# A change to a kernel

A Trainium2 kernel in Tile. Each change is traced through the code before it is run; then its result is given, and at the end why.

## The inputs

From the reference program:

~~~python
kernel_name = 'mk_cond_resid_d2_seqx_r8_4ef627'
~~~

The reference program's inputs, by name, type and shape:

~~~text
x: float32 [64, 32, 512]
itok_B_0_15: int32 [64]
itok_Bx16_0_63: int32 [64, 16]
itok_B_207_1644: int32 [64]
L0_cond_weights: float32 [16, 32, 32]
L1_cond_Wq: float32 [4096, 512]
L1_cond_Wk: float32 [1024, 512]
L1_cond_Wv: float32 [1024, 512]
L1_cond_Wo: float32 [512, 4096]
L1_cond_q_norm_w: float32 [128]
L1_cond_k_norm_w: float32 [128]
L1_cond_k_cache: float32 [64, 32, 8, 128]
L1_cond_v_cache: float32 [64, 32, 8, 128]
~~~

## The kernel

This version passes the check below. Parts that the changes do not touch are left out, as marked.

~~~python
import math
from contextlib import ExitStack
import numpy as np
import concourse.bass as bass
import concourse.tile as tile
from concourse import mybir
from concourse.masks import make_identity
from concourse._compat import with_exitstack
F32 = mybir.dt.float32
I32 = mybir.dt.int32
AF = mybir.ActivationFunctionType
ALU = mybir.AluOpType
AX = mybir.AxisListType
PSUM = bass.MemoryType.PSUM
DRAM = bass.MemoryType.DRAM
P = 128
B, S, HID = 64, 32, 512
D, HQ, HK = 128, 32, 8
REP = HQ // HK
PAGES, PSIZE, NPP = 64, 32, 16
L = NPP * PSIZE
LK = L + S
NCOND = 16
BT = P // S
NT = B // BT
NHH = 2
GH = HK // NHH
QH = GH * REP
KC = HID // P
VC = L // P
THETA = 10000.0
EPS = 1e-6
SCALE = 1.0 / math.sqrt(D)
NEG = -1e30
PSLOT = P // PSIZE
TWO_PI = 2.0 * math.pi
C1 = 6.28125
C2 = float((np.float32(TWO_PI - C1).view(np.uint32) & np.uint32(0xFFFFF000)).view(np.float32))
C3 = TWO_PI - C1 - C2
ROUND = 12582912.0
PI_IN = 3.1415925
ZROW = PAGES * PSIZE
DIRECT = BT + 2
PARTS = 4
WARM = 24
TRIG = 2
DEN_LOW, DEN_HIGH = 1e-15, 1e15
@with_exitstack
def cond_resid_paged_attention_kernel(
    ctx: ExitStack,
    tc: tile.TileContext,
    x: bass.AP,
    cond: bass.AP,
    lens: bass.AP,
    lens_row: bass.AP,
    pages: bass.AP,
# ... lines 57 to 68 left out
):
    nc = tc.nc
    HD = D // 2
    const = ctx.enter_context(tc.tile_pool(name="const", bufs=1))
    dram = ctx.enter_context(tc.tile_pool(name="dram", bufs=1, space=DRAM))
# ... lines 74 to 77 left out
    cond_sb = const.tile([P, NT], I32, tag="cond", name="cond_sb")
    nc.sync.dma_start(cond_sb, cond)
    lens_sb = const.tile([P, NT], I32, tag="lens", name="lens_sb")
    nc.scalar.dma_start(lens_sb, lens)
    freq = const.tile([P, HD], F32, tag="freq", name="freq")
    nc.scalar.dma_start(freq, inv_freq.partition_broadcast(P))
    norm_w = {}
    for name, src in (("q", qn_w), ("k", kn_w)):
        norm_w[name] = const.tile([P, D], F32, tag=f"norm_{name}", name=f"norm_{name}")
        nc.scalar.dma_start(norm_w[name], src.partition_broadcast(P))
    pages_sb = const.tile([B, NPP], I32, tag="pages", name="pages_sb")
    nc.scalar.dma_start(pages_sb, pages)
    lens_all_i = const.tile([P, B], I32, tag="lens_all_i", name="lens_all_i")
    nc.scalar.dma_start(lens_all_i, lens_row.partition_broadcast(P))
    part_i = const.tile([P, 1], I32, tag="part_i", name="part_i")
    nc.gpsimd.iota(part_i, pattern=[[0, 1]], base=0, channel_multiplier=1)
    ident = const.tile([P, P], F32, tag="ident", name="ident")
    make_identity(nc, ident)
    row_i = const.tile([P, 1], I32, tag="row_i", name="row_i")
    nc.vector.tensor_scalar(row_i, part_i, S - 1, None, ALU.bitwise_and)
    row = const.tile([P, 1], F32, tag="row", name="row")
    nc.vector.tensor_copy(row, row_i)
    cond_idx = const.tile([P, NT], I32, tag="cond_idx", name="cond_idx")
    nc.vector.tensor_scalar(cond_idx, cond_sb, float(S), row, ALU.mult, ALU.add)
    part = const.tile([P, 1], F32, tag="part", name="part")
    nc.vector.tensor_copy(part, part_i)
    v_idx = const.tile([P, B, VC], I32, tag="v_idx", name="v_idx")
    valid = const.tile([P, DIRECT, VC], F32, tag="valid", name="valid")
    v_row = const.tile([P, DIRECT * VC], I32, tag="v_row", name="v_row")
    pos = const.tile([P, NT], F32, tag="pos", name="pos")
    lens_all = const.tile([P, B], F32, tag="lens_all", name="lens_all")
    cos = const.tile([P, NT, HD], F32, tag="cos", name="cos")
    sin = const.tile([P, NT, HD], F32, tag="sin", name="sin")
    half_pi = const.tile([P, 1], F32, tag="half_pi", name="half_pi")
    minus_half = const.tile([P, GH], F32, tag="minus_half", name="minus_half")
    table_one = const.tile([P, ZROW // P * GH], F32, tag="table_one", name="table_one")
    rden = const.tile([P, NHH * NT * BT, GH], F32, tag="rden", name="rden")
    key_no = {}
    def positions():
        nc.vector.memset(half_pi, math.pi / 2)
        nc.vector.memset(minus_half, -0.5)
        nc.vector.tensor_copy(pos, lens_sb)
        nc.vector.tensor_scalar(pos, pos, row, None, ALU.add)
    def angles(t0, tmp):
        t1 = t0 + TRIG
        n = TRIG * HD
        ang, turns, red = (tmp[:, i, :] for i in range(3))
        nc.vector.tensor_tensor(
            ang.rearrange("p (t f) -> p t f", f=HD),
            freq.unsqueeze(1).to_broadcast([P, TRIG, HD]),
            pos[:, t0:t1].unsqueeze(2).to_broadcast([P, TRIG, HD]),
            ALU.mult,
        )
        nc.vector.tensor_scalar(turns, ang, 1.0 / TWO_PI, ROUND, ALU.mult, ALU.add)
        nc.vector.tensor_scalar(turns, turns, ROUND, None, ALU.subtract)
        nc.vector.scalar_tensor_tensor(red, turns, -C1, ang, ALU.mult, ALU.add)
        nc.vector.scalar_tensor_tensor(red, turns, -C2, red, ALU.mult, ALU.add)
        nc.vector.scalar_tensor_tensor(red, turns, -C3, red, ALU.mult, ALU.add)
        nc.vector.tensor_scalar(red, red, PI_IN, -PI_IN, ALU.min, ALU.max)
        nc.scalar.activation(sin[:, t0:t1, :].rearrange("p t f -> p (t f)"), red, AF.Sin)
        nc.scalar.activation(turns, red, AF.Abs)
        nc.scalar.activation(
            cos[:, t0:t1, :].rearrange("p t f -> p (t f)"),
            turns,
            AF.Sin,
            bias=half_pi,
            scale=-1.0,
        )
    def keys_there(to, n):
        for c in range(VC):
            nc.vector.tensor_scalar(to[:, :, c], lens_all[:, 0:n], key_no[c], None, ALU.is_gt)
    def cached_rows(pages_at):
        row2 = const.tile([P, 1], F32, tag="row2", name="row2")
        nc.vector.tensor_scalar(row2, row, float(NHH), None, ALU.mult)
        nc.vector.tensor_scalar(
            v_row,
            pages_at[:, 0 : DIRECT * VC],
            float(PSIZE * NHH),
            row2,
            ALU.mult,
            ALU.add,
        )
        nc.vector.tensor_copy(lens_all, lens_all_i)
        for c in range(VC):
            key_no[c] = const.tile([P, 1], F32, tag=f"key{c}", name=f"key{c}")
            nc.vector.tensor_scalar_add(key_no[c], part, float(c * P))
        keys_there(valid, DIRECT)
    def table_rows(pages_at, there, at):
        keys_there(there.rearrange("p (b c) -> p b c", c=VC), B)
        past = const.tile([P, 1], F32, tag="past", name="past")
        nc.vector.tensor_scalar_add(past, row, -float(ZROW))
        nc.vector.tensor_scalar(at, pages_at, float(PSIZE), past, ALU.mult, ALU.add)
        nc.vector.tensor_tensor(at, at, there, ALU.mult)
        nc.vector.tensor_scalar_add(
            v_idx.rearrange("p b c -> p (b c)"), at, float(ZROW)
        )
    x1t_d = [
        dram.tile([P, KC * P], F32, tag=f"x1t_d{t}", name=f"x1t_d{t}") for t in range(NT)
    ]
    v_tab = [
        dram.tile([ZROW + 1, GH * (D + 1)], F32, tag=f"v_tab{hh}", name=f"v_tab{hh}")
        for hh in range(NHH)
    ]
    acc_d = [dram.tile([P, HID], F32, tag=f"acc_d{t}", name=f"acc_d{t}") for t in range(NT)]
    def run(exact):
        with ExitStack() as pools:
            steps_of(exact, pools)
    def steps_of(exact, pools):
        def pool(name, bufs, **kw):
            return pools.enter_context(
                tc.tile_pool(name=f"{name}_{int(exact)}", bufs=bufs, **kw)
            )
        wpool = pool("weights", 1)
        kv = pool("kv", 1 if exact else 2)
        act = pool("act", 2)
        work = pool("work", 2)
# ... lines 194 to 203 left out
        uid = f"x{int(exact)}"
        v_bufs = [
            wpool.tile([P, VC, GH, D + 1], F32, tag=f"v{i}", name=f"v{i}_{uid}")
            for i in range(2)
        ]
        vn_bufs = [
            wpool.tile([P, GH, D + 1], F32, tag=f"vn{i}", name=f"vn{i}_{uid}")
            for i in range(2)
        ]
        last = {}
        wt = {}
        def load_w(kind, hh, g=0):
            if kind == "q":
                src = wq[:, (hh * QH + g * REP) * D : (hh * QH + (g + 1) * REP) * D]
            elif kind == "o":
                src = wo[(hh * QH + g * REP) * D : (hh * QH + (g + 1) * REP) * D, :]
            else:
                src = (wk if kind == "k" else wv)[:, hh * GH * D : (hh + 1) * GH * D]
            t = wpool.tile(
                [P, 4, 512], F32, tag=f"w{kind}{g}", name=f"w{kind}{g}_{hh}_{uid}"
            )
            wt[kind, hh, g] = t
            if kind == "o" and not exact:
                src = src.rearrange("(h j p) e -> h p j e", h=REP, p=S)
                for h in range(REP):
                    nc.sync.dma_start(t[h * S : (h + 1) * S, :, :], src[h])
                return
            nc.sync.dma_start(t, src.rearrange("(c p) e -> p c e", p=P))
        def load_cond_weights(t):
            w_sel = work.tile([P, S], F32, tag="w_sel", name=f"w_sel_{t}_{uid}")
            nc.gpsimd.indirect_dma_start(
                out=w_sel,
                out_offset=None,
                in_=w_cond,
                in_offset=bass.IndirectOffsetOnAxis(ap=cond_idx[:, t : t + 1], axis=0),
            )
            return w_sel
        def load_x(t):
            xt = work.tile([P, HID], F32, tag="acc", name=f"xt_{t}_{uid}", bufs=3)
            nc.sync.dma_start(xt, x[t * P : (t + 1) * P, :])
            return xt, load_cond_weights(t)
        last_k = []
        def load_k(hh, b):
            k_raw = kv.tile([P, NPP, GH, PSIZE], F32, tag="k_t", name=f"k_t_{hh}_{b}_{uid}")
            with ExitStack() as order:
                if exact and last_k:
                    order.enter_context(tc.issue_after(last_k[0]))
                _, page = nc.values_load_multi_w_load_instructions(
                    pages_sb[b : b + 1, :],
                    engines=[mybir.EngineType.SP],
                    min_val=0,
                    max_val=PAGES - 1,
                    skip_runtime_bounds_check_because="a block table names pages of the cache",
                )
            for j in range(NPP):
                ins = nc.sync.dma_start(
                    k_raw[:, j, :, :].rearrange("p g r -> p (g r)"),
                    kt[hh, bass.ds(page[j], 1)].rearrange("o d e -> (o d) e"),
                )
            last_k[:] = [ins.ins]
            return k_raw
        def mask_v(b, c, raw, eng=None):
            v_t, ok = v_bufs[b % 2], valid[:, b, c : c + 1]
            if eng is nc.scalar:
                nc.scalar.activation(v_t[:, c, :, 0:D], raw, AF.Copy, scale=ok)
            else:
                nc.vector.tensor_scalar(v_t[:, c, :, 0:D], raw, ok, None, ALU.mult)
            nc.vector.tensor_copy(v_t[:, c, :, D], ok.to_broadcast([P, GH]))
        def load_v(hh, b):
            v_t = v_bufs[b % 2]
            if not exact and not hh and b < DIRECT:
                if b < BT:
                    own = wpool.tile([P, VC, GH, D], F32, tag=f"wo{b}", name=f"raw_{b}")
                for c in range(VC):
                    if b < BT:
                        raw = own[:, c, :, :]
                    else:
                        raw = work.tile([P, GH, D], F32, tag="raw", name=f"raw_{b}_{c}")
                    nc.gpsimd.indirect_dma_start(
                        out=raw.rearrange("p g d -> p (g d)"),
                        out_offset=None,
                        in_=vc,
                        in_offset=bass.IndirectOffsetOnAxis(
                            ap=v_row[:, b * VC + c : b * VC + c + 1], axis=0
                        ),
                    )
                    if b >= BT:
                        mask_v(b, c, raw)
                return v_t if b >= BT else (v_t, own)
            for c in range(VC):
                nc.gpsimd.indirect_dma_start(
                    out=v_t[:, c, :, :].rearrange("p g d -> p (g d)"),
                    out_offset=None,
                    in_=v_tab[hh],
                    in_offset=bass.IndirectOffsetOnAxis(ap=v_idx[:, b, c : c + 1], axis=0),
                )
            return v_t
        def table_ones(hh):
            nc.sync.dma_start(
                v_tab[hh][0:ZROW, :].rearrange("(p k) (g e) -> p k g e", p=P, g=GH)[
                    :, :, :, D : D + 1
                ],
                table_one.rearrange("p (k g e) -> p k g e", g=GH, e=1),
            )
        def table_part(hh, i):
            rows = slice(i * ZROW // PARTS, (i + 1) * ZROW // PARTS)
            nc.sync.dma_start(
                v_tab[hh][rows, :].rearrange("n (g e) -> n g e", g=GH)[:, :, 0:D],
                vc.rearrange("(n h) (g d) -> h n g d", h=NHH, g=GH)[hh, rows],
            )
        def zero_row(hh):
            zeros = work.tile([1, GH * (D + 1)], F32, tag="raw", name=f"zeros{hh}")
            nc.vector.memset(zeros, 0.0)
            nc.sync.dma_start(v_tab[hh][ZROW : ZROW + 1, :], zeros)
        class Step:
            def __init__(self, n):
                self.n, self.hh, self.t = n, n // NT, n % NT
                self.name = f"{n}_{uid}"
                self.qt = {}
        def x1_a(st, mix=True):
            nonlocal x_next
            t = st.t
            if st.hh:
                st.acc = work.tile([P, HID], F32, tag="acc", name=f"acc_{st.name}", bufs=3)
                nc.sync.dma_start(st.acc, acc_d[t])
                st.x1t = work.tile([P, KC, P], F32, tag="x1t", name=f"x1t_{st.name}", bufs=1)
                nc.sync.dma_start(st.x1t.rearrange("p c q -> p (c q)"), x1t_d[t])
                return
            st.acc, w_sel = x_next
            st.bd = bd = work.tile([P, P], F32, tag="bd", name=f"bd_{st.name}")
            nc.gpsimd.memset(bd, 0.0)
            for i in range(BT):
                blk = slice(i * S, (i + 1) * S)
                nc.vector.tensor_copy(bd[blk, blk], w_sel[blk, :])
            if mix:
                x1_c(st)
            if t + 1 < NT and exact:
                x_next = load_x(t + 1)
        def x1_c(st):
            pm = ps_p.tile([P, 512], F32, tag="pp", name=f"pmix_{st.name}")
            nc.tensor.matmul(pm, st.bd, st.acc, start=True, stop=True)
            nc.vector.tensor_tensor(st.acc, pm, st.acc, ALU.add)
        def x1_b(st):
            if st.hh:
                return
            pm = ps_p.tile([P, KC, P], F32, tag="pp", name=f"px1t_{st.name}")
            for c in range(KC):
                nc.tensor.transpose(pm[:, c, :], st.acc[:, c * P : (c + 1) * P], ident)
            st.x1t = work.tile([P, KC, P], F32, tag="x1t", name=f"x1t_{st.name}", bufs=1)
            nc.scalar.copy(st.x1t, pm)
            nc.sync.dma_start(x1t_d[st.t], st.x1t.rearrange("p c q -> p (c q)"))
        def rot_tables(st):
            st.rot = {}
            c, s = cos[:, st.t, :], sin[:, st.t, :]
            for name, w in norm_w.items():
                cw = work.tile(
                    [P, 2, HD],
                    F32,
                    tag=f"cw_{name}",
                    name=f"cw_{name}_{st.name}",
                    bufs=1,
                )
                sw = work.tile(
                    [P, 2, HD],
                    F32,
                    tag=f"sw_{name}",
                    name=f"sw_{name}_{st.name}",
                    bufs=1,
                )
                w1, w2 = w[:, 0:HD], w[:, HD:D]
                nc.gpsimd.tensor_tensor(cw[:, 0, :], w1, c, ALU.mult)
                nc.gpsimd.tensor_tensor(cw[:, 1, :], w2, c, ALU.mult)
                nc.vector.scalar_tensor_tensor(
                    sw[:, 0, :], w2, -1.0, s, ALU.mult, ALU.mult
                )
                nc.gpsimd.tensor_tensor(sw[:, 1, :], w1, s, ALU.mult)
                st.rot[name] = cw, sw
        def project(st, w, name):
            pp = ps_p.tile([P, 512], F32, tag="pp", name=name)
            for c in range(KC):
                nc.tensor.matmul(
                    pp, st.x1t[:, c, :], w[:, c, :], start=(c == 0), stop=(c == KC - 1)
                )
            return pp
        def norm_rope(st, pp, name, kind):
            cw, sw = st.rot[kind]
            p4 = pp.rearrange("p (h e f) -> p h e f", h=4, e=2)
            sq = work.tile([P, 4, D], F32, tag="w2", name=f"sq_{name}", bufs=1)
            nc.scalar.activation(
                sq.rearrange("p h d -> p (h d)"), pp, AF.Square, scale=1.0 / math.sqrt(D)
            )
            ms = small.tile([P, 4], F32, tag="ms", name=f"ms_{name}")
            nc.vector.tensor_reduce(ms, sq, AX.X, ALU.add)
            nc.vector.tensor_scalar_add(ms, ms, EPS)
            rs = small.tile([P, 4], F32, tag="rs", name=f"rs_{name}")
            last["pool"] = nc.gpsimd.tensor_tensor(rs, ms, minus_half, ALU.pow).ins
            r = work.tile([P, 4, 2, HD], F32, tag="w1", name=f"rope_{name}")
            u = work.tile([P, 4, 2, HD], F32, tag="w2", name=f"ropeu_{name}", bufs=1)
            nc.vector.tensor_tensor(
                r.rearrange("p h e f -> p h (e f)"),
                pp.rearrange("p (h d) -> p h d", h=4),
                cw.rearrange("p e f -> p (e f)").unsqueeze(1).to_broadcast([P, 4, D]),
                ALU.mult,
            )
            for e in range(2):
# ... lines 409 to 420 left out
        def transposed(rd, name):
            pt = ps_p.tile([P, 4, P], F32, tag="pp", name=f"pt_{name}")
            for h in range(4):
                nc.tensor.transpose(pt[:, h, :], rd[:, h, :], ident)
            return pt
        def k_a(st):
            if st.n > 1 or exact:
                rot_tables(st)
            name = f"k_{st.name}"
            pp = project(st, wt["k", st.hh, 0], f"pp_{name}")
            st.k_rope = norm_rope(st, pp, name, "k")
        def k_b(st):
            pt = transposed(st.k_rope, f"k_{st.name}")
            st.kn = act.tile([P, GH, P], F32, tag="kn", name=f"kn_{st.name}")
            nc.scalar.copy(st.kn, pt)
        def v_a(st):
            pp = project(st, wt["v", st.hh, 0], f"pp_v_{st.name}")
            st.vn = vn_bufs[st.n % 2]
            nc.scalar.copy(st.vn[:, :, 0:D], pp.rearrange("p (g d) -> p g d", g=GH))
        def q_a(st, g):
            name = f"q_{st.name}_{g}"
            pp = project(st, wt["q", st.hh, g], f"pp_{name}")
            st.qt[g] = norm_rope(st, pp, name, "q")
        def q_b(st, g):
            pt = transposed(st.qt[g], f"q_{st.name}_{g}")
            qt = act.tile([P, BT, REP, S], F32, tag=f"qt{g}", name=f"qt_{st.name}_{g}")
            nc.scalar.copy(
                qt.rearrange("p b h s -> p h b s"),
                pt.rearrange("p h (b s) -> p h b s", b=BT),
            )
            st.qt[g] = qt
        def out_proj(st):
            po = ps_p.tile([P, HID], F32, tag="pp", name=f"pout_{st.name}")
            for i in range(QH):
                nc.tensor.matmul(
                    po,
                    st.ot[:, i, :],
                    wt["o", st.hh, i // 4][:, i % 4, :],
                    start=(i == 0),
                    stop=(i == QH - 1),
                )
            nc.vector.tensor_tensor(st.acc, po, st.acc, ALU.add)
            if exact or st is steps[-1]:
                store(st)
        def store(st):
            nc.sync.dma_start(
                out[st.t * P : (st.t + 1) * P, :] if st.hh else acc_d[st.t], st.acc
            )
        def new_ot(st):
            st.ot = act.tile([P, QH, P], F32, tag="ot", name=f"ot_{st.name}", bufs=1)
        class Batch:
            def __init__(self, st, bt):
                self.st, self.bt = st, bt
                self.n = st.n * BT + bt
                self.name = f"{st.name}_{bt}"
                self.b = st.t * BT + bt
                self.k_raw = load_k(st.hh, self.b)
                self.k, self.pr = {}, {}
            def load_values(self):
                self.v_t = load_v(self.st.hh, self.b)
                if isinstance(self.v_t, tuple):
                    self.v_t, raw = self.v_t
                    for c in range(VC):
                        mask_v(self.b, c, raw[:, c, :, :])
        def queries(ba, g):
            return ba.st.qt[g][:, ba.bt].rearrange("p h s -> p (h s)")
        def head_keys(ba, g, eng=None):
            k = work.tile([P, NPP, PSIZE], F32, tag="kh", name=f"kh_{ba.name}_{g}", bufs=4)
            if eng is nc.scalar:
                nc.scalar.copy(k, ba.k_raw[:, :, g, :])
            else:
                last["dve"] = nc.vector.tensor_copy(k, ba.k_raw[:, :, g, :]).ins
            ba.k[g] = k.rearrange("p j r -> p (j r)")
        def scores(ba, g):
            ps = ps_s.tile([P, VC, P], F32, tag="ps", name=f"ps_{ba.name}_{g}")
            for c in range(VC):
                nc.tensor.matmul(
                    ps[:, c, :],
                    ba.k[g][:, c * P : (c + 1) * P],
                    queries(ba, g),
                    start=True,
                    stop=True,
                )
            pr = work.tile([P, VC, P], F32, tag="pr", name=f"pr_{ba.name}_{g}", bufs=3)
            last["act"] = nc.scalar.activation(pr, ps, AF.Exp, scale=SCALE).ins
            ba.pr[g] = pr
        def new_scores(st):
            ps = ps_p.tile([P, GH, P], F32, tag="pp", name=f"psn_{st.name}")
# ... lines 509 to 518 left out
            st.pn = work.tile([P, GH, P], F32, tag="pn", name=f"pn_{st.name}", bufs=1)
            nc.scalar.activation(st.pn, ps, AF.Exp, scale=SCALE)
        def new_values(st, g0):
            if g0 == 0:
                st.nv = work.tile(
                    [P, BT, GH, D + 1], F32, tag="nv", name=f"nv_{st.name}", bufs=1
                )
            pv = [
                ps_p.tile([P, 2, D + 1], F32, tag="pp", name=f"pnv_{st.name}_{g0}_{bt}")
                for bt in range(BT)
            ]
            for i in range(2):
                for bt in range(BT):
                    own = slice(bt * S, (bt + 1) * S)
                    nc.tensor.matmul(
                        pv[bt][:, i, :],
                        st.pn[own, g0 + i, :],
                        st.vn[own, g0 + i, :],
                        start=True,
                        stop=True,
                    )
            for bt in range(BT):
                nc.scalar.copy(st.nv[:, bt, g0 : g0 + 2, :], pv[bt])
        def values(ba, g):
            if g % 2 == 0:
                ba.po = ps_o.tile([P, 2, D + 1], F32, tag="po", name=f"po_{ba.name}_{g}")
            for c in range(VC):
                nc.tensor.matmul(
                    ba.po[:, g % 2, :],
                    ba.pr[g][:, c, :],
                    ba.v_t[:, c, g, :],
                    start=(c == 0),
                    stop=(c == VC - 1),
                )
            if g == 0:
                ba.o = work.tile([P, GH, D], F32, tag="o", name=f"o_{ba.name}", bufs=1)
            if g % 2:
                both = slice(g - 1, g + 1)
                t = ba.st.nv[:, ba.bt, both, :]
                nc.vector.tensor_tensor(t, ba.po, t, ALU.add)
                rd = rden[:, ba.n, both]
                nc.vector.reciprocal(rd, t[:, :, D])
                nc.vector.tensor_tensor(
                    ba.o[:, both, :],
                    t[:, :, 0:D],
                    rd.unsqueeze(2).to_broadcast([P, 2, D]),
                    ALU.mult,
                )
        def turn(ba):
            nc.vector.transpose(
                ba.st.ot[:, :, ba.bt * S : (ba.bt + 1) * S],
                ba.o.rearrange("p g (j d) -> p (g j) d", d=S),
            )
        def exact_batch(ba, key_no):
            st, bt = ba.st, ba.bt
            ba.load_values()
            vn_b = kv.tile([S, GH, D + 1], F32, tag="vn_b", name=f"vn_b_{ba.name}")
            nc.gpsimd.dma_start(vn_b, st.vn[bt * S : (bt + 1) * S, :, :])
            mask = kv.tile([P, LK], F32, tag="mask", name=f"mask_{ba.name}")
            nc.vector.tensor_scalar(
                mask, key_no, lens_all[:, ba.b : ba.b + 1], NEG, ALU.is_ge, ALU.mult
            )
            for g in range(GH):
                name = f"{ba.name}_{g}"
                q = queries(ba, g)
                ps = ps_s.tile([P, LK], F32, tag="ps", name=f"ps_{name}")
                nc.tensor.matmul(
                    ps[:, 0:L], q, ba.k_raw[:, :, g, :], start=True, stop=True
                )
                nc.tensor.matmul(
                    ps[:, L:LK],
                    q,
                    st.kn[:, g, bt * S : (bt + 1) * S],
                    start=True,
                    stop=True,
                )
                p = work.tile([P, LK], F32, tag="sm", name=f"sm_{name}")
                nm = small.tile([P, 1], F32, tag="nm", name=f"nm_{name}")
                nc.vector.tensor_tensor_reduce(
                    p, ps, mask, -SCALE, 3.0e38, ALU.add, ALU.min, nm
                )
                den = small.tile([P, 1], F32, tag="den", name=f"den_{name}")
                nc.scalar.activation(p, p, AF.Exp, bias=nm, scale=-1.0, accum_out=den)
                rd = small.tile([P, 1], F32, tag="rd", name=f"rd_{name}")
                nc.vector.reciprocal(rd, den)
                nc.vector.tensor_scalar(p, p, rd, None, ALU.mult)
                pt = ps_t.tile([P, VC, P], F32, tag="pt", name=f"ppt_{name}")
                for c in range(VC):
                    nc.tensor.transpose(pt[:, c, :], p[:, c * P : (c + 1) * P], ident)
                po = ps_o.tile([P, 2, P], F32, tag="po", name=f"po_{name}")
                nc.tensor.transpose(po[0:S, 1, :], p[:, L:LK], ident)
                pts = work.tile([P, VC + 1, P], F32, tag="pts", name=f"pts_{name}")
                nc.scalar.copy(pts[:, 0:VC, :], pt)
                nc.scalar.copy(pts[0:S, VC, :], po[0:S, 1, :])
                o = po[:, 0, :]
                for c in range(VC):
                    nc.tensor.matmul(
                        o, ba.v_t[:, c, g, 0:D], pts[:, c, :], start=(c == 0), stop=False
                    )
                nc.tensor.matmul(
                    o, vn_b[:, g, 0:D], pts[0:S, VC, :], start=False, stop=True
                )
                nc.vector.tensor_copy(
                    st.ot[:, g * REP : (g + 1) * REP, bt * S : (bt + 1) * S],
                    o.rearrange("p (h s) -> p h s", h=REP),
                )
        steps = [Step(n) for n in range(NHH * NT)]
        x_next = load_x(0)
        if exact:
            nc.gpsimd.memset(vn_bufs[0], 0.0)
            nc.gpsimd.memset(vn_bufs[1], 0.0)
            key_no = wpool.tile([P, LK], F32, tag="key_no", name="key_no")
            key_no_i = work.tile([P, LK], I32, tag="sm", name="key_no_i")
            nc.gpsimd.iota(key_no_i, pattern=[[1, LK]], base=0, channel_multiplier=0)
            nc.vector.tensor_copy(key_no, key_no_i)
            nc.vector.memset(key_no[:, L:LK], -1e9)
            for st in steps:
                if st.t == 0:
                    load_w("k", st.hh)
                    load_w("v", st.hh)
                    for g in range(GH):
                        load_w("q", st.hh, g)
                        load_w("o", st.hh, g)
                x1_a(st)
                x1_b(st)
# ... lines 644 to 654 left out
        first, second = steps[0:2]
        load_w("q", 0, 0)
        load_w("k", 0)
        load_w("q", 0, 1)
        batch = Batch(first, 0)
        load_w("q", 0, 2)
        load_w("v", 0)
        load_w("q", 0, 3)
        x_second = load_x(1)
        later = Batch(first, 1)
        nc.gpsimd.memset(table_one, 1.0)
        table_ones(0)
        def keep_warm(n):
            warm = ps_p.tile([P, P], F32, tag="pp", name="warm")
            for _ in range(n):
                nc.tensor.matmul(warm, ident, ident, start=True, stop=True)
        keep_warm(WARM)
        pages_at = work.tile([P, B * VC], I32, tag="pr", name="pages_at", bufs=3)
        nc.scalar.dma_start(pages_at, pages_v)
        positions()
        trig = work.tile([P, 3, TRIG * HD], F32, tag="trig", name="trig0", bufs=1)
        angles(0, trig)
        x1_a(first, mix=False)
        x1_c(first)
        keep_warm(6)
# ... lines 680 to 682 left out
        cached_rows(pages_at)
        nc.vector.memset(vn_bufs[0][:, :, D : D + 1], 1.0)
        nc.vector.memset(vn_bufs[1][:, :, D : D + 1], 1.0)
        trig = work.tile([P, 3, TRIG * HD], F32, tag="trig", name="trig1", bufs=1)
        angles(TRIG, trig)
        batch.v_t, raw = load_v(0, 0)
        q_a(first, 0)
        k_a(first)
        for g in range(GH):
            head_keys(batch, g, nc.scalar)
        q_a(first, 1)
        q_b(first, 0)
        scores(batch, 0)
        for c in range(VC):
            mask_v(0, c, raw[:, c, :, :], nc.scalar)
        q_a(first, 2)
        k_b(first)
        x_next = x_second
        x1_a(second, mix=False)
        v_a(first)
        q_b(first, 1)
        scores(batch, 1)
        values(batch, 0)
        q_a(first, 3)
        rot_tables(second)
        q_b(first, 2)
        scores(batch, 2)
        head_keys(later, 0, nc.scalar)
        head_keys(later, 1, nc.scalar)
        x1_c(second)
        x1_b(second)
        rows_at = work.tile([P, 2, B * VC], F32, tag="w1", name="rows_at")
        table_rows(pages_at, rows_at[:, 0, :], rows_at[:, 1, :])
        later.load_values()
        v_a(second)
        q_b(first, 3)
        scores(batch, 3)
        new_scores(first)
        new_values(first, 0)
        values(batch, 1)
        new_values(first, 2)
        head_keys(later, 2)
        head_keys(later, 3)
        values(batch, 2)
        opening.close()
        def pieces(st):
# ... lines 729 to 737 left out
            }
            if st is second:
                do[6] = (k_b, (q_b, 0))
            return do
        valued, turned = (batch, GH - 1), batch
        new_ot(first)
        batch, later = later, Batch(first, 2)
        x_next = load_x(2)
        for st in steps:
            if st.n:
                new_ot(st)
            ahead = steps[st.n + 1] if st.n + 1 < len(steps) else None
            fill = pieces(ahead) if ahead else {}
            for bt in range(0 if st.n else 1, BT):
                this = batch
                for g in range(GH):
                    slot = bt * GH + g
                    scores(this, g)
                    if slot == 0:
                        new_scores(st)
                    if slot in (1, 2):
                        new_values(st, 2 * (slot - 1))
                    for piece in fill.get(slot, ()):
                        if isinstance(piece, tuple):
                            piece[0](ahead, piece[1])
                        else:
                            piece(ahead)
                    if slot == 3:
                        out_proj(steps[st.n - 1])
                        if st.n + 1 < NT // TRIG:
                            tmp = work.tile(
                                [P, 3, TRIG * HD], F32, tag="trig", name=f"trig_{st.n}", bufs=1
                            )
                            with tc.issue_after(last["dve"]), tc.issue_after(last["act"]):
                                angles((st.n + 1) * TRIG, tmp)
                    if slot == 5 and st.n:
                        store(steps[st.n - 1])
                    if slot == 6 and 0 < st.n and st.n + 2 < NT:
                        x_next = load_x(st.n + 2)
                    if st.n == 0 and slot in (4, 5, 6, 7):
                        table_part(0, slot - 4)
                    if st.n == 5 and slot == 5:
                        table_ones(1)
                    if 6 <= st.n < 10 and slot == 5:
                        table_part(1, st.n - 6)
                    if st.n in (0, 10) and slot == 8:
                        zero_row(st.n // 10)
                    if st.n in (0, NT) and slot in (12, 13, 14, 15):
                        load_w("o", st.hh, slot - 12)
                    if st.t == NT - 2 and st.hh + 1 < NHH:
                        if slot == 11:
                            load_w("k", st.hh + 1)
                            load_w("v", st.hh + 1)
                        if slot in (12, 13):
                            for i in range(2):
                                load_w("q", st.hh + 1, 2 * (slot - 12) + i)
                    if valued is not None:
                        values(*valued)
                    valued = this, g
                    if g == 1 and turned is not None:
                        turn(turned)
                    if later is not None:
                        head_keys(later, g)
                        if g == 2:
                            with tc.issue_after(last["pool"]):
                                later.load_values()
                turned = this
                batch, later = later, None
                n = st.n * BT + bt + 2
                if n < NHH * NT * BT:
                    later = Batch(steps[n // BT], n % BT)
        values(*valued)
        turn(turned)
        out_proj(steps[-1])
        rd = rden.rearrange("p n g -> p (n g)")
        good = work.tile([P, NHH * NT * BT * GH], F32, tag="w1", name="good")
        nc.vector.tensor_scalar(good, rd, DEN_LOW, None, ALU.is_ge)
        nc.vector.scalar_tensor_tensor(good, rd, DEN_HIGH, good, ALU.is_le, ALU.mult)
        count = small.tile([P, 1], F32, tag="ms", name="count")
        nc.vector.tensor_reduce(count, good, AX.X, ALU.add)
        ones = small.tile([P, 1], F32, tag="rs", name="ones")
        nc.vector.memset(ones, 1.0)
        pc = ps_p.tile([1, 1], F32, tag="pp", name="pcount")
# ... lines 821 to 824 left out
    redo = const.tile([1, 1], I32, tag="redo", name="redo")
# ... lines 826 to 856 left out
def kernel(**inputs):
# ... lines 858 to 861 left out
    for name, a in _laid_out({k: np.asarray(v) for k, v in inputs.items()}).items():
        arrays[f"in_{name}_dram"] = a
        args.append(
            nc.dram_tensor(
# ... lines 866 to 868 left out
    args.append(nc.dram_tensor("out_0_dram", (B * S, HID), F32, kind="ExternalOutput").ap())
# ... lines 870 to 874 left out
~~~

## The check

Each version is built for the chip and then run in the instruction-level simulator with its race detector on. The run must end, and the outputs must be finite and agree with the reference within bounds. A version can fail by a data race, a semaphore race, a deadlock, NaN or inf, wrong values, a read of memory that it has not written, or a refusal by the build. The simulator fills memory that was never written with NaN and refuses most reads of bytes that still belong to an earlier tile. Tile gives a tile its slot at its first write; tiles of one tag take their slots in the order in which the code first writes them, while other ready work may be reordered; a deadlock over slots is found when the kernel is built.

## Change 1, to the kernel above

~~~diff
--- before.py
+++ after.py
@@ -39,9 +39,7 @@
 C3 = TWO_PI - C1 - C2
 ROUND = 12582912.0
 PI_IN = 3.1415925
-ZROW = PAGES * PSIZE
-DIRECT = BT + 2
-PARTS = 4
+RAW = 3
 WARM = 24
 TRIG = 2
 DEN_LOW, DEN_HIGH = 1e-15, 1e15
@@ -87,8 +85,6 @@
         nc.scalar.dma_start(norm_w[name], src.partition_broadcast(P))
     pages_sb = const.tile([B, NPP], I32, tag="pages", name="pages_sb")
     nc.scalar.dma_start(pages_sb, pages)
-    lens_all_i = const.tile([P, B], I32, tag="lens_all_i", name="lens_all_i")
-    nc.scalar.dma_start(lens_all_i, lens_row.partition_broadcast(P))
     part_i = const.tile([P, 1], I32, tag="part_i", name="part_i")
     nc.gpsimd.iota(part_i, pattern=[[0, 1]], base=0, channel_multiplier=1)
     ident = const.tile([P, P], F32, tag="ident", name="ident")
@@ -101,18 +97,15 @@
     nc.vector.tensor_scalar(cond_idx, cond_sb, float(S), row, ALU.mult, ALU.add)
     part = const.tile([P, 1], F32, tag="part", name="part")
     nc.vector.tensor_copy(part, part_i)
-    v_idx = const.tile([P, B, VC], I32, tag="v_idx", name="v_idx")
-    valid = const.tile([P, DIRECT, VC], F32, tag="valid", name="valid")
-    v_row = const.tile([P, DIRECT * VC], I32, tag="v_row", name="v_row")
+    valid = const.tile([P, B, VC], F32, tag="valid", name="valid")
+    v_row = const.tile([P, B * VC], I32, tag="v_row", name="v_row")
     pos = const.tile([P, NT], F32, tag="pos", name="pos")
     lens_all = const.tile([P, B], F32, tag="lens_all", name="lens_all")
     cos = const.tile([P, NT, HD], F32, tag="cos", name="cos")
     sin = const.tile([P, NT, HD], F32, tag="sin", name="sin")
     half_pi = const.tile([P, 1], F32, tag="half_pi", name="half_pi")
     minus_half = const.tile([P, GH], F32, tag="minus_half", name="minus_half")
-    table_one = const.tile([P, ZROW // P * GH], F32, tag="table_one", name="table_one")
     rden = const.tile([P, NHH * NT * BT, GH], F32, tag="rden", name="rden")
-    key_no = {}
     def positions():
         nc.vector.memset(half_pi, math.pi / 2)
         nc.vector.memset(minus_half, -0.5)
@@ -143,40 +136,21 @@
             bias=half_pi,
             scale=-1.0,
         )
-    def keys_there(to, n):
-        for c in range(VC):
-            nc.vector.tensor_scalar(to[:, :, c], lens_all[:, 0:n], key_no[c], None, ALU.is_gt)
-    def cached_rows(pages_at):
+    def cached_rows(pages_at, lens_at):
         row2 = const.tile([P, 1], F32, tag="row2", name="row2")
         nc.vector.tensor_scalar(row2, row, float(NHH), None, ALU.mult)
         nc.vector.tensor_scalar(
-            v_row,
-            pages_at[:, 0 : DIRECT * VC],
-            float(PSIZE * NHH),
-            row2,
-            ALU.mult,
-            ALU.add,
+            v_row, pages_at, float(PSIZE * NHH), row2, ALU.mult, ALU.add
         )
-        nc.vector.tensor_copy(lens_all, lens_all_i)
+        nc.vector.tensor_copy(lens_all, lens_at)
         for c in range(VC):
-            key_no[c] = const.tile([P, 1], F32, tag=f"key{c}", name=f"key{c}")
-            nc.vector.tensor_scalar_add(key_no[c], part, float(c * P))
-        keys_there(valid, DIRECT)
-    def table_rows(pages_at, there, at):
-        keys_there(there.rearrange("p (b c) -> p b c", c=VC), B)
-        past = const.tile([P, 1], F32, tag="past", name="past")
-        nc.vector.tensor_scalar_add(past, row, -float(ZROW))
-        nc.vector.tensor_scalar(at, pages_at, float(PSIZE), past, ALU.mult, ALU.add)
-        nc.vector.tensor_tensor(at, at, there, ALU.mult)
-        nc.vector.tensor_scalar_add(
-            v_idx.rearrange("p b c -> p (b c)"), at, float(ZROW)
-        )
+            key = const.tile([P, 1], F32, tag=f"key{c}", name=f"key{c}")
+            nc.vector.tensor_scalar_add(key, part, float(c * P))
+            nc.vector.tensor_scalar(valid[:, :, c], lens_all, key, None, ALU.is_gt)
+    def other_half(by):
+        nc.gpsimd.tensor_scalar(v_row, v_row, by, None, ALU.add)
     x1t_d = [
         dram.tile([P, KC * P], F32, tag=f"x1t_d{t}", name=f"x1t_d{t}") for t in range(NT)
-    ]
-    v_tab = [
-        dram.tile([ZROW + 1, GH * (D + 1)], F32, tag=f"v_tab{hh}", name=f"v_tab{hh}")
-        for hh in range(NHH)
     ]
     acc_d = [dram.tile([P, HID], F32, tag=f"acc_d{t}", name=f"acc_d{t}") for t in range(NT)]
     def run(exact):
@@ -230,7 +204,7 @@
                 return
             nc.sync.dma_start(t, src.rearrange("(c p) e -> p c e", p=P))
         def load_cond_weights(t):
-            w_sel = work.tile([P, S], F32, tag="w_sel", name=f"w_sel_{t}_{uid}")
+            w_sel = work.tile([P, S], F32, tag="w_sel", name=f"w_sel_{t}_{uid}", bufs=1)
             nc.gpsimd.indirect_dma_start(
                 out=w_sel,
                 out_offset=None,
@@ -241,7 +215,7 @@
         def load_x(t):
             xt = work.tile([P, HID], F32, tag="acc", name=f"xt_{t}_{uid}", bufs=3)
             nc.sync.dma_start(xt, x[t * P : (t + 1) * P, :])
-            return xt, load_cond_weights(t)
+            return xt
         last_k = []
         def load_k(hh, b):
             k_raw = kv.tile([P, NPP, GH, PSIZE], F32, tag="k_t", name=f"k_t_{hh}_{b}_{uid}")
@@ -262,59 +236,24 @@
                 )
             last_k[:] = [ins.ins]
             return k_raw
-        def mask_v(b, c, raw, eng=None):
-            v_t, ok = v_bufs[b % 2], valid[:, b, c : c + 1]
-            if eng is nc.scalar:
-                nc.scalar.activation(v_t[:, c, :, 0:D], raw, AF.Copy, scale=ok)
-            else:
-                nc.vector.tensor_scalar(v_t[:, c, :, 0:D], raw, ok, None, ALU.mult)
-            nc.vector.tensor_copy(v_t[:, c, :, D], ok.to_broadcast([P, GH]))
-        def load_v(hh, b):
-            v_t = v_bufs[b % 2]
-            if not exact and not hh and b < DIRECT:
-                if b < BT:
-                    own = wpool.tile([P, VC, GH, D], F32, tag=f"wo{b}", name=f"raw_{b}")
-                for c in range(VC):
-                    if b < BT:
-                        raw = own[:, c, :, :]
-                    else:
-                        raw = work.tile([P, GH, D], F32, tag="raw", name=f"raw_{b}_{c}")
-                    nc.gpsimd.indirect_dma_start(
-                        out=raw.rearrange("p g d -> p (g d)"),
-                        out_offset=None,
-                        in_=vc,
-                        in_offset=bass.IndirectOffsetOnAxis(
-                            ap=v_row[:, b * VC + c : b * VC + c + 1], axis=0
-                        ),
-                    )
-                    if b >= BT:
-                        mask_v(b, c, raw)
-                return v_t if b >= BT else (v_t, own)
-            for c in range(VC):
-                nc.gpsimd.indirect_dma_start(
-                    out=v_t[:, c, :, :].rearrange("p g d -> p (g d)"),
-                    out_offset=None,
-                    in_=v_tab[hh],
-                    in_offset=bass.IndirectOffsetOnAxis(ap=v_idx[:, b, c : c + 1], axis=0),
-                )
-            return v_t
-        def table_ones(hh):
-            nc.sync.dma_start(
-                v_tab[hh][0:ZROW, :].rearrange("(p k) (g e) -> p k g e", p=P, g=GH)[
-                    :, :, :, D : D + 1
-                ],
-                table_one.rearrange("p (k g e) -> p k g e", g=GH, e=1),
-            )
-        def table_part(hh, i):
-            rows = slice(i * ZROW // PARTS, (i + 1) * ZROW // PARTS)
-            nc.sync.dma_start(
-                v_tab[hh][rows, :].rearrange("n (g e) -> n g e", g=GH)[:, :, 0:D],
-                vc.rearrange("(n h) (g d) -> h n g d", h=NHH, g=GH)[hh, rows],
-            )
-        def zero_row(hh):
-            zeros = work.tile([1, GH * (D + 1)], F32, tag="raw", name=f"zeros{hh}")
-            nc.vector.memset(zeros, 0.0)
-            nc.sync.dma_start(v_tab[hh][ZROW : ZROW + 1, :], zeros)
+        def fetch_v(b, c):
+            raw = work.tile([P, GH, D], F32, tag="raw", name=f"raw_{b}_{c}_{uid}", bufs=RAW)
+            nc.gpsimd.indirect_dma_start(
+                out=raw.rearrange("p g d -> p (g d)"),
+                out_offset=None,
+                in_=vc,
+                in_offset=bass.IndirectOffsetOnAxis(
+                    ap=v_row[:, b * VC + c : b * VC + c + 1], axis=0
+                ),
+            )
+            return raw
+        def mask_v(b, c, raw):
+            ok = valid[:, b, c : c + 1]
+            nc.scalar.activation(v_bufs[b % 2][:, c, :, 0:D], raw, AF.Copy, scale=ok)
+        def mask_ones(b):
+            nc.gpsimd.tensor_copy(
+                v_bufs[b % 2][:, :, :, D], valid[:, b, :].unsqueeze(2).to_broadcast([P, VC, GH])
+            )
         class Step:
             def __init__(self, n):
                 self.n, self.hh, self.t = n, n // NT, n % NT
@@ -330,7 +269,7 @@
                 nc.sync.dma_start(st.x1t.rearrange("p c q -> p (c q)"), x1t_d[t])
                 return
             st.acc, w_sel = x_next
-            st.bd = bd = work.tile([P, P], F32, tag="bd", name=f"bd_{st.name}")
+            st.bd = bd = work.tile([P, P], F32, tag="bd", name=f"bd_{st.name}", bufs=1)
             nc.gpsimd.memset(bd, 0.0)
             for i in range(BT):
                 blk = slice(i * S, (i + 1) * S)
@@ -338,7 +277,7 @@
             if mix:
                 x1_c(st)
             if t + 1 < NT and exact:
-                x_next = load_x(t + 1)
+                x_next = load_x(t + 1), load_cond_weights(t + 1)
         def x1_c(st):
             pm = ps_p.tile([P, 512], F32, tag="pp", name=f"pmix_{st.name}")
             nc.tensor.matmul(pm, st.bd, st.acc, start=True, stop=True)
@@ -396,7 +335,7 @@
             nc.vector.tensor_reduce(ms, sq, AX.X, ALU.add)
             nc.vector.tensor_scalar_add(ms, ms, EPS)
             rs = small.tile([P, 4], F32, tag="rs", name=f"rs_{name}")
-            last["pool"] = nc.gpsimd.tensor_tensor(rs, ms, minus_half, ALU.pow).ins
+            nc.gpsimd.tensor_tensor(rs, ms, minus_half, ALU.pow)
             r = work.tile([P, 4, 2, HD], F32, tag="w1", name=f"rope_{name}")
             u = work.tile([P, 4, 2, HD], F32, tag="w2", name=f"ropeu_{name}", bufs=1)
             nc.vector.tensor_tensor(
@@ -475,13 +414,18 @@
                 self.name = f"{st.name}_{bt}"
                 self.b = st.t * BT + bt
                 self.k_raw = load_k(st.hh, self.b)
-                self.k, self.pr = {}, {}
-            def load_values(self):
-                self.v_t = load_v(self.st.hh, self.b)
-                if isinstance(self.v_t, tuple):
-                    self.v_t, raw = self.v_t
-                    for c in range(VC):
-                        mask_v(self.b, c, raw[:, c, :, :])
+                self.k, self.pr, self.raw = {}, {}, {}
+                self.v_t = v_bufs[self.b % 2]
+            def fetch(self, c):
+                self.raw[c] = fetch_v(self.b, c)
+            def fill(self, c):
+                mask_v(self.b, c, self.raw[c])
+            def values_of_all(self):
+                for c in range(VC):
+                    self.fetch(c)
+                for c in range(VC):
+                    self.fill(c)
+                mask_ones(self.b)
         def queries(ba, g):
             return ba.st.qt[g][:, ba.bt].rearrange("p h s -> p (h s)")
         def head_keys(ba, g, eng=None):
@@ -571,7 +515,7 @@
             )
         def exact_batch(ba, key_no):
             st, bt = ba.st, ba.bt
-            ba.load_values()
+            ba.values_of_all()
             vn_b = kv.tile([S, GH, D + 1], F32, tag="vn_b", name=f"vn_b_{ba.name}")
             nc.gpsimd.dma_start(vn_b, st.vn[bt * S : (bt + 1) * S, :, :])
             mask = kv.tile([P, LK], F32, tag="mask", name=f"mask_{ba.name}")
@@ -623,7 +567,7 @@
                     o.rearrange("p (h s) -> p h s", h=REP),
                 )
         steps = [Step(n) for n in range(NHH * NT)]
-        x_next = load_x(0)
+        x_next = load_x(0), load_cond_weights(0)
         if exact:
             nc.gpsimd.memset(vn_bufs[0], 0.0)
             nc.gpsimd.memset(vn_bufs[1], 0.0)
@@ -634,6 +578,7 @@
             nc.vector.memset(key_no[:, L:LK], -1e9)
             for st in steps:
                 if st.t == 0:
+                    other_half(1.0 if st.hh else -1.0)
                     load_w("k", st.hh)
                     load_w("v", st.hh)
                     for g in range(GH):
@@ -662,8 +607,6 @@
         load_w("q", 0, 3)
         x_second = load_x(1)
         later = Batch(first, 1)
-        nc.gpsimd.memset(table_one, 1.0)
-        table_ones(0)
         def keep_warm(n):
             warm = ps_p.tile([P, P], F32, tag="pp", name="warm")
             for _ in range(n):
@@ -671,21 +614,25 @@
         keep_warm(WARM)
         pages_at = work.tile([P, B * VC], I32, tag="pr", name="pages_at", bufs=3)
         nc.scalar.dma_start(pages_at, pages_v)
+        lens_at = work.tile([P, B], I32, tag="pr", name="lens_at", bufs=3)
+        nc.scalar.dma_start(lens_at, lens_row.partition_broadcast(P))
         positions()
-        trig = work.tile([P, 3, TRIG * HD], F32, tag="trig", name="trig0", bufs=1)
+        trig = work.tile([P, 3, TRIG * HD], F32, tag="raw", name="trig0", bufs=RAW)
         angles(0, trig)
         x1_a(first, mix=False)
         x1_c(first)
+        x_next = x_second, load_cond_weights(1)
         keep_warm(6)
         x1_b(first)
         keep_warm(4)
         rot_tables(first)
-        cached_rows(pages_at)
+        cached_rows(pages_at, lens_at)
         nc.vector.memset(vn_bufs[0][:, :, D : D + 1], 1.0)
         nc.vector.memset(vn_bufs[1][:, :, D : D + 1], 1.0)
-        trig = work.tile([P, 3, TRIG * HD], F32, tag="trig", name="trig1", bufs=1)
+        trig = work.tile([P, 3, TRIG * HD], F32, tag="raw", name="trig1", bufs=RAW)
         angles(TRIG, trig)
-        batch.v_t, raw = load_v(0, 0)
+        for c in range(RAW):
+            batch.fetch(c)
         q_a(first, 0)
         k_a(first)
         for g in range(GH):
@@ -693,15 +640,20 @@
         q_a(first, 1)
         q_b(first, 0)
         scores(batch, 0)
-        for c in range(VC):
-            mask_v(0, c, raw[:, c, :, :], nc.scalar)
+        batch.fill(0)
+        batch.fetch(3)
+        batch.fill(1)
+        batch.fill(2)
+        mask_ones(batch.b)
         q_a(first, 2)
         k_b(first)
-        x_next = x_second
         x1_a(second, mix=False)
         v_a(first)
         q_b(first, 1)
         scores(batch, 1)
+        batch.fill(3)
+        for c in range(RAW):
+            later.fetch(c)
         values(batch, 0)
         q_a(first, 3)
         rot_tables(second)
@@ -711,9 +663,6 @@
         head_keys(later, 1, nc.scalar)
         x1_c(second)
         x1_b(second)
-        rows_at = work.tile([P, 2, B * VC], F32, tag="w1", name="rows_at")
-        table_rows(pages_at, rows_at[:, 0, :], rows_at[:, 1, :])
-        later.load_values()
         v_a(second)
         q_b(first, 3)
         scores(batch, 3)
@@ -721,6 +670,11 @@
         new_values(first, 0)
         values(batch, 1)
         new_values(first, 2)
+        later.fill(0)
+        later.fetch(3)
+        for c in range(1, VC):
+            later.fill(c)
+        mask_ones(later.b)
         head_keys(later, 2)
         head_keys(later, 3)
         values(batch, 2)
@@ -742,7 +696,9 @@
         valued, turned = (batch, GH - 1), batch
         new_ot(first)
         batch, later = later, Batch(first, 2)
-        x_next = load_x(2)
+        for c in range(RAW):
+            later.fetch(c)
+        x_next = load_x(2), load_cond_weights(2)
         for st in steps:
             if st.n:
                 new_ot(st)
@@ -766,24 +722,16 @@
                         out_proj(steps[st.n - 1])
                         if st.n + 1 < NT // TRIG:
                             tmp = work.tile(
-                                [P, 3, TRIG * HD], F32, tag="trig", name=f"trig_{st.n}", bufs=1
+                                [P, 3, TRIG * HD], F32, tag="raw", name=f"trig_{st.n}", bufs=RAW
                             )
                             with tc.issue_after(last["dve"]), tc.issue_after(last["act"]):
                                 angles((st.n + 1) * TRIG, tmp)
                     if slot == 5 and st.n:
                         store(steps[st.n - 1])
                     if slot == 6 and 0 < st.n and st.n + 2 < NT:
-                        x_next = load_x(st.n + 2)
-                    if st.n == 0 and slot in (4, 5, 6, 7):
-                        table_part(0, slot - 4)
-                    if st.n == 5 and slot == 5:
-                        table_ones(1)
-                    if 6 <= st.n < 10 and slot == 5:
-                        table_part(1, st.n - 6)
-                    if st.n in (0, 10) and slot == 8:
-                        zero_row(st.n // 10)
-                    if st.n in (0, NT) and slot in (12, 13, 14, 15):
-                        load_w("o", st.hh, slot - 12)
+                        x_next = load_x(st.n + 2), load_cond_weights(st.n + 2)
+                    if st.n == 0 and 5 <= slot < 9 or st.n == NT and slot >= 12:
+                        load_w("o", st.hh, (slot - 5 if st.n == 0 else slot - 12))
                     if st.t == NT - 2 and st.hh + 1 < NHH:
                         if slot == 11:
                             load_w("k", st.hh + 1)
@@ -799,13 +747,20 @@
                     if later is not None:
                         head_keys(later, g)
                         if g == 2:
-                            with tc.issue_after(last["pool"]):
-                                later.load_values()
+                            later.fill(0)
+                            later.fetch(3)
+                            for c in range(1, VC):
+                                later.fill(c)
+                            mask_ones(later.b)
                 turned = this
                 batch, later = later, None
                 n = st.n * BT + bt + 2
                 if n < NHH * NT * BT:
                     later = Batch(steps[n // BT], n % BT)
+                    if n == NT * BT:
+                        other_half(1.0)
+                    for c in range(RAW):
+                        later.fetch(c)
         values(*valued)
         turn(turned)
         out_proj(steps[-1])
~~~

### Trace

1. The hunks, in the diff's order.
- Constants: `ZROW`, `DIRECT` and `PARTS` go; `RAW = 3` comes.
- `const` pool: `lens_all_i`, `v_idx`, `table_one` and the `key_no` dictionary go. `valid` becomes `[P, B, VC]` and `v_row` becomes `[P, B * VC]`.
- `cached_rows` takes `lens_at` and fills all batches. `table_rows`, `keys_there` and `v_tab` go; `other_half` adds a number to `v_row` on GpSimd.
- `w_sel` and `bd` go to `bufs=1`; `load_x` no longer loads the condition weights.
- `load_v` and the table functions become `fetch_v` (tag `raw`, three slots), `mask_v` (ScalarE) and `mask_ones` (GpSimd).
- `norm_rope` no longer records `last["pool"]`.
- `Batch` gains `fetch`, `fill` and `values_of_all`; the exact path uses the last of these.
- The opening adds `lens_at` under tag `pr` and puts the `trig` tiles under tag `raw`.
- The main loop fetches three pieces ahead and the fourth at `g == 2`; the `wo` loads of step 0 move to slots 5 to 8.

2. Are the row numbers right? `v_row` is `pages_at * 64 + row * 2`, with `row2` being `row * NHH`. The removed `table_part` read `vc` as `"(n h) (g d)"`, so row `2n + h` holds half `h` of cache row `n`. The value 64·page + 2·row is exactly that row for half 0, at most 64·63 + 62 = 4094. VectorE computes in fp32 and is exact below 2^24, as the Trainium skill's VectorE page says. Columns `b * VC + c` run from 0 to 255, which is the width of `pages_at`. Half 0 is correct.

3. Does half 1 arrive at the right time? `n = st.n * BT + bt + 2` equals 64 at step 15, `bt = 2`. The batch in `later` during that `bt` was 63, and its `fetch(3)` was traced at `g == 2`, before this point. So every half-0 gather precedes `other_half(1.0)`, and batch 64's `fetch(0)` follows it. The write to `v_row` overlaps both the earlier gathers' offset operand and the later ones', so Tile records the WAR and the RAW. The first trip (batches 0 and 1) and batch 2 use the unshifted table. The last, n = 127, is created at step 31, `bt = 1`, with `v_row` still at +1.

4. What does the exact path find in `v_row`? If it follows the fast one, the fast one leaves +1. Then `other_half(-1.0)` at step 0 restores 0, and `other_half(1.0)` at step 16 gives +1. The order of the two runs stands in lines left out, but `valid` and `lens_all` are filled only by the fast part, so the code supposes that order.

5. Who writes `valid` and `lens_all` before use? `lens_at` is loaded on the ScalarE queue, `cached_rows` copies it, and each `valid[:, :, c]` compares it with `key`, which is `part + 128c`. Four values of `c` cover all four columns for 64 batches. `fill(0)` comes later. The last column of `v_bufs` is written by `mask_ones`: `[:, :, :, D]` is `[P, 4, 4]`, and `valid[:, b, :]` broadcasts to the same shape. All of it lies in SBUF, which GpSimd may access. In the opening, `mask_ones(batch.b)` and `fill(3)` both precede `values(batch, 0)`.

6. Can the `raw` tag jam on the fast path? First writes run trig0, trig1, raw(0,0), raw(0,1), raw(0,2), raw(0,3), raw(1,0) and on. raw(0,1) takes trig0's slot and raw(0,2) takes trig1's; both are released by `angles`, which needs no gather. raw(0,3) follows `fill(0)`; raw(1,0..2) follow the remaining fills.
   Middle trip, step 1: at slot 2 the order is `fill(0)`, `fetch(3)`, `fill(1..3)`. At slot 3 `tmp` enters as a fourth tenant and takes a filled piece's slot. The next `Batch` then fetches three, the last of which waits at worst for `angles`. The order edges on `last["dve"]` and `last["act"]` point to `head_keys` and `scores` traced earlier, so none points forward. No cycle shows here.

7. Exact path: `values_of_all` fetches four pieces into three slots before any fill. Does `fetch(3)` wait for ever? It needs raw(b,0) released, which needs `fill(0)`. That is a ScalarE activation depending on raw(b,0), `valid` and the earlier readers of `v_bufs`. It does not depend on `fetch(3)`; it sits on another engine, and Tile's release depends on accessors rather than on the place of the `tile()` call. The fill is ready work that may go while the gather waits, so there is a wait but no cycle.

8. Is a value buffer overwritten while read? In trip `g == 2` for batch n, `later` (n+1) writes `v_bufs[(n+1) % 2]`, last read by `values` of batch n−1 at `g = 3`. That is traced as `valued` at `g = 0` of batch n. For batch 2 the reader is `(batch, GH - 1)`, run at the first trip of the loop. At the half boundary `b` goes from 63 to 0, so parity alternates. Tile places the wait on each recorded overlap.

9. The single slots. `w_sel`: load 0 is read by `x1_a(first)`, then load 1 is traced and read by `x1_a(second)`, then load 2. In the loop the next load is at slot 6; the place of `x1_a` in `pieces` is left out, but its read of `x_next` must follow the assignment meant for it in either version. `bd`: `x1_c(first)` precedes `x1_a(second)`, and `x1_c(second)` precedes the loop. The returned pair still matches `st.acc, w_sel = x_next`.

10. Tag `pr`, three slots: pages_at, lens_at, pr0, pr1, pr2, pr3. pr1 and pr2 wait for `cached_rows`, traced before; pr3 waits for `values(batch, 0)`, traced before `scores(batch, 3)`. Nothing reads `pages_at` later now that `table_rows` is gone.

11. The `wo` loads. With `st.n == 0`, slots 5 to 8 give g = 0 to 3; `out_proj(steps[0])` runs at step 1, slot 3. With `st.n == NT`, slots 12 to 15 give 0 to 3, after `out_proj(steps[15])` at slot 3. Tags `wo0` to `wo3` have no earlier tenant than these loads now.

12. Space. Fast path, `const`: `valid` and `v_row` add 928 each; `v_idx` 1024, `lens_all_i` 256, `table_one` 256 and `past` 4 go, so +316. `work`: `raw` was 2 × 2064 (the `zeros` tile) and is 3 × 2048, so +2016; `trig` −1536, `w_sel` −128, `bd` −512, so −160. Net +156 bytes.
   Visible sum: weights 102560, kv 16384, act 28672, work 49856, const 14716, together 212188 against about 212992. Small tiles, padding and left-out tags are not in it, so the total stays open but the growth is tiny. The exact path gains `raw` 6144, yet its visible sum is about 193 KB in thousands, with room left.

13. Forecast. The riskiest new accesses are the in-place `other_half` between gathers and the four fetches over three slots in `values_of_all`. The first is closed by trace order and the recorded overlap on `v_row`; the second by `fill(0)` needing nothing from `fetch(3)`. The remaining doubt is a refusal for space on the fast path, where the margin is thin. No fault follows from the printed lines, so the version is expected to pass.

Verdict before the run: it passes the check (chance of passing: 80 in 100).

### Result

The version passed the check.

## Why change 1 passed

A near version deadlocked:

~~~text
DeadlockException: Deadlock detected!
Tile w_sel_1_x0_231 (needed by I-234, InstDMACopy from kernel.py::208) is waiting for a slot of tag 'w_sel' of pool 'work_0' (bufs=1); all of that tag's slots are held by w_sel_0_x0_163.
If the tiles on a line above must be live at the same time, raise bufs= for their tag or give some of them another tag.
  line 825, in kernel: with tile.TileContext(nc) as tc:
~~~

From that version to this one:

~~~diff
--- before.py
+++ after.py
@@ -216,5 +216,5 @@
             xt = work.tile([P, HID], F32, tag="acc", name=f"xt_{t}_{uid}", bufs=3)
             nc.sync.dma_start(xt, x[t * P : (t + 1) * P, :])
-            return xt, load_cond_weights(t)
+            return xt
         last_k = []
         def load_k(hh, b):
@@ -278,5 +278,5 @@
                 x1_c(st)
             if t + 1 < NT and exact:
-                x_next = load_x(t + 1)
+                x_next = load_x(t + 1), load_cond_weights(t + 1)
         def x1_c(st):
             pm = ps_p.tile([P, 512], F32, tag="pp", name=f"pmix_{st.name}")
@@ -568,5 +568,5 @@
                 )
         steps = [Step(n) for n in range(NHH * NT)]
-        x_next = load_x(0)
+        x_next = load_x(0), load_cond_weights(0)
         if exact:
             nc.gpsimd.memset(vn_bufs[0], 0.0)
@@ -622,4 +622,5 @@
         x1_a(first, mix=False)
         x1_c(first)
+        x_next = x_second, load_cond_weights(1)
         keep_warm(6)
         x1_b(first)
@@ -647,5 +648,4 @@
         q_a(first, 2)
         k_b(first)
-        x_next = x_second
         x1_a(second, mix=False)
         v_a(first)
@@ -699,5 +699,5 @@
         for c in range(RAW):
             later.fetch(c)
-        x_next = load_x(2)
+        x_next = load_x(2), load_cond_weights(2)
         for st in steps:
             if st.n:
@@ -730,5 +730,5 @@
                         store(steps[st.n - 1])
                     if slot == 6 and 0 < st.n and st.n + 2 < NT:
-                        x_next = load_x(st.n + 2)
+                        x_next = load_x(st.n + 2), load_cond_weights(st.n + 2)
                     if st.n == 0 and 5 <= slot < 9 or st.n == NT and slot >= 12:
                         load_w("o", st.hh, (slot - 5 if st.n == 0 else slot - 12))
~~~

The change cuts tag `w_sel` to `bufs=1`. That is safe when every load of condition weights is traced after the reads of the one before. For the second step this is done by `x_next = x_second, load_cond_weights(1)`, which follows `x1_a(first, mix=False)` and `x1_c(first)`.

In the near version `load_x(1)` itself returned `load_cond_weights(t)`, so `x_second = load_x(1)` put the gather of `w_sel_1` ahead of `x1_a(first, mix=False)`. The message says `w_sel_1_x0_231`, needed by I-234, waits while `w_sel_0_x0_163` holds the only slot. That slot is freed by the `tensor_copy(bd[blk, blk], w_sel[blk, :])` lines of `x1_a`. They need `nc.gpsimd.memset(bd, 0.0)`, which is traced after the gather on the same GpSimd queue. Likely this closes the cycle; the message does not name the memset.

The rule comes from the message, the code's order and that inference about the memset: with one slot, on an engine that issues its instructions in the order written, a gather must not stand ahead of work that the old tile's last reader needs on that engine. `values_of_all` shows the contrast: `fetch(3)` precedes `fill(0)`, yet the fills run on ScalarE and need nothing later from GpSimd, and it built.

On a chip. No chip run of this version is shown, and a pass in the simulator leaves that open.

The trace in hindsight. The forecast was right. Step 9 decided it: "load 0 is read by `x1_a(first)`, then load 1 is traced" is the very order that the near version lacked, though step 13 ranked `other_half` and the four fetches as riskier and step 9 did not mention the memset of `bd`. The recounts agree: +316, −160, net +156 and 212188 bytes, batch 64 at step 15, `bt = 2`, and row 4094. Step 4 rested on left-out run order, step 9 partly on `pieces`, step 12 on unseen tags. The result settles the space doubt of step 12 and the slot wait of step 7: both paths were built.

To carry over. When a change cuts a tag to one slot, check that each load into it is traced after the previous tile's last readers, and, on an engine that issues its instructions in the order written, that no work those readers need, such as a memset, stands behind the load on the same engine.
